# A change to a kernel

A Trainium2 kernel in raw Bass. Each change is traced through the code before it is run; then its result is given, and at the end why.

## The inputs

The reference program's inputs, by name, type and shape:

~~~text
L0_attn_hidden_states: float32 [4, 256, 256]
L0_attn_w_qkv: float32 [768, 256]
L0_attn_q_norm_w: float32 [256]
L0_attn_k_norm_w: float32 [256]
L0_attn_w_o: float32 [256, 256]
L0_ffn_w_up_q: int32 [1024, 256]
L0_ffn_w_up_scale: float32 [1024, 4]
L0_ffn_b_up: float32 [1024]
L0_ffn_w_up_lora_a: float32 [256, 16]
L0_ffn_w_up_lora_b: float32 [16, 1024]
L0_ffn_w_down_q: int32 [256, 1024]
L0_ffn_w_down_scale: float32 [256, 16]
L0_ffn_b_down: float32 [256]
L0_ffn_w_down_lora_a: float32 [1024, 16]
L0_ffn_w_down_lora_b: float32 [16, 256]
L1_attn_W_xproj: float32 [160, 256]
L1_attn_b_xproj: float32 [160]
L1_attn_W_dt: float32 [256, 128]
L1_attn_b_dt: float32 [256]
L1_attn_A_log: float32 [256, 16]
L1_ffn_ln1_w: float32 [256]
L1_ffn_ln2_w: float32 [256]
L1_ffn_Wq: float32 [256, 4096]
L1_ffn_Wk: float32 [256, 512]
L1_ffn_Wv: float32 [256, 512]
L1_ffn_Wo: float32 [4096, 256]
L1_ffn_Wr: float32 [256, 32]
L1_ffn_expert_bias: float32 [32]
L1_ffn_Wg: float32 [32, 256, 128]
L1_ffn_Wu: float32 [32, 256, 128]
L1_ffn_Wd: float32 [32, 128, 256]
L1_ffn_Wsg: float32 [256, 128]
L1_ffn_Wsu: float32 [256, 128]
L1_ffn_Wsd: float32 [128, 256]
~~~

## The kernel

This version passes the check below. Parts that the changes do not touch are left out, as marked.

~~~python
from contextlib import ExitStack
import numpy as np
import concourse.bass as bass
from concourse import mybir
F32 = mybir.dt.float32
F32R = mybir.dt.float32r
BF16 = mybir.dt.bfloat16
I32 = mybir.dt.int32
ALU = mybir.AluOpType
ACT = mybir.ActivationFunctionType
AX = mybir.AxisListType
ds = bass.ds
P = 128
B, S, D = 4, 256, 256
# ... lines 15 to 24 left out
DR, NS = 128, 16
NH1, KVH1, HD1 = 32, 4, 128
REP1 = NH1 // KVH1
# ... lines 28 to 43 left out
class Norm:
    def __init__(self, core, tag, sb, eps, weight=None, twice=None, rms=False, plain=None, z=None):
# ... lines 46 to 61 left out
    def vector(self, dve, x, arrived=None, meanwhile=None):
        own = self.count = Count(dve, self.own)
        halves = [slice(h * TH, (h + 1) * TH) for h in range(2)]
        for h, ts in enumerate(halves):
# ... lines 66 to 73 left out
            if self.rms:
                own.add(dve.tensor_tensor(self.ve2[:, ts], self.mv[:, ts, 0], self.mv[:, ts, 0], ALU.mult))
# ... lines 76 to 83 left out
        if self.twice is not None:
            for h, ts in enumerate(halves):
                dve.wait_ge(self.rstd_ready, h + 1)
                own.add(dve.tensor_tensor(self.ve2[:, ts], self.rs[:, ts], self.rs[:, ts], ALU.mult))
                own.settle()
                own.add(dve.tensor_tensor(self.ve2[:, ts], self.ve2[:, ts], self.mv[:, ts, 1], ALU.mult))
# ... lines 90 to 92 left out
        for h, ts in enumerate(halves):
            if self.twice is not None:
                dve.wait_ge(self.rstd_ready, 2 + h + 1)
                own.add(dve.tensor_tensor(self.rs2[:, ts], self.rs2[:, ts], self.rs[:, ts], ALU.mult))
# ... lines 97 to 99 left out
            for t in range(h * TH, (h + 1) * TH):
                if self.rms:
                    ins = dve.tensor_scalar(self.y[:, t, :], x[:, t, :], scale[:, t:t + 1], None, ALU.mult)
                else:
                    ins = dve.tensor_scalar(self.y[:, t, :], x[:, t, :], self.mv[:, t, 0:1], scale[:, t:t + 1],
                                            ALU.subtract, ALU.mult)
                ins.then_inc(self.normed, 1)
        self.low(dve)
        if self.z is not None:
            for t in range(NT):
                own.add(dve.tensor_scalar(self.z[:, t, :], x[:, t, :], self.mv[:, t, 0:1], self.rs[:, t:t + 1],
                                          ALU.subtract, ALU.mult))
        own.settle()
    def low(self, dve):
        for n, (half, k) in enumerate((h, k) for h in range(2) for k in range(KD)):
# ... lines 115 to 119 left out
            elif self.weight is not None:
                dve.scalar_tensor_tensor(self.c.xt_l[:, k, cols], bank, self.weight[:, k:k + 1],
                                         f(self.c.xt_h[:, k, cols]), ALU.mult, ALU.subtract).then_inc(self.lo_ready, 1)
# ... lines 123 to 152 left out
        sb = lambda name, shape, dt: ctx.enter_context(nc.sbuf_tensor(name, shape, dt))
        self.psum = ctx.enter_context(nc.psum_tensor("psum", [P, 8, 512], F32))
# ... lines 155 to 163 left out
        sb = lambda name, shape, dt: ctx.enter_context(self.nc.sbuf_tensor(name, shape, dt))
# ... lines 165 to 167 left out
def windowed_attention(core, x_in, w_qkv_t, q_norm_w, k_norm_w, w_o_t, consts, ffn):
    nc, sem, psum = core.nc, core.sem, core.psum
    QK = 2 * D
    BANDS = 3 * P
    FH = P // HD0
    scope, sb = core.stage()
    with scope:
# ... lines 175 to 185 left out
        mask = sb("mask", [P, BANDS], BF16)
# ... lines 187 to 199 left out
        sums = sb("sums", [P, 4, 2], F32)
        rden = sb("rden", [P, 4, 2], F32)
        prob = norm.y[:].rearrange("p t n -> p (t n)")[:, 0:4 * BANDS].rearrange("p (j n) -> p j n", j=4)
        pt = sb("pt", [P, 2, BANDS], F32)
# ... lines 204 to 227 left out
        rden_ready = sem("a_denominators_inverted")
# ... lines 229 to 234 left out
        QKB, VB, TURNB = (4, 5), (6, 7), (0, 1, 2, 3)
# ... lines 236 to 238 left out
        def items(b, first, last, more):
            for s in range(first, last):
                if s % 2 == 0 and (more or s + 2 < last):
                    yield "scores", b + (s + 2) // NH0, (s + 2) % NH0 // 2
                if more or s < FH:
                    at = b + (s + FH) // NH0, (s + FH) % NH0 // FH * 4
                    if 1 <= s % FH <= 4:
                        yield "stage_qk", at[0], at[1] + s % FH - 1
                    if s % FH == 4:
                        yield "stage_v", at[0], at[1] // 4
                if s % 2 == 0:
                    yield "softmax", b + s // NH0, s % NH0
                    yield "softmax", b + s // NH0, s % NH0 + 1
                    yield "divide", b + s // NH0, s % NH0
                    if more or s + 2 < last:
                        yield "peak", b + (s + 2) // NH0, (s + 2) % NH0 // 2
                    yield "divide", b + s // NH0, s % NH0 + 1
                if s >= 1:
                    yield "turn", b + (s - 1) // NH0, (s - 1) % NH0
                if s >= 2:
                    yield "values", b + (s - 2) // NH0, (s - 2) % NH0
                if s >= 2 and (s - 2) % FH == FH - 1:
                    yield "finish", b + (s - 2) // NH0, (s - 2) % NH0 // FH
        def run(eng, does):
            def all_of(work):
                for kind, b, n in work:
                    if kind in does:
                        does[kind](b, n)
            all_of([("scores", 0, 0), ("peak", 0, 0), *items(0, 0, 2, True)])
            with eng.Fori(0, B - 1) as b:
                all_of(items(b, 2, NH0 + 2, True))
            all_of(items(B - 1, 2, NH0, False))
            j = NH0 - 1
            all_of([("turn", B - 1, j), ("values", B - 1, j - 1), ("values", B - 1, j), ("finish", B - 1, 1)])
        with nc.Block() as block:
            @block.sync
            def _(sp):
# ... lines 276 to 280 left out
                for n, w in enumerate((q_norm_w, k_norm_w)):
                    sp.dma_start(norm_w[:, n, :], w.rearrange("(a n) -> a n", a=1).to_broadcast([P, D]))\
# ... lines 283 to 289 left out
            def _(act):
# ... lines 291 to 315 left out
                def softmax(b, j):
                    n, p = j // 2, j % 2
                    act.wait_ge(max_ready, NH0 // 2 * b + (n + 1))
                    for i, cols in enumerate((slice(0, P), slice(P, BANDS))):
                        bank = psum[:, SCORE + j % 4, i * S:i * S + (i + 1) * P]
                        act.activation(prob[:, j % 4, cols], bank, ACT.Exp, bias=neg_max[:, n % 2, i, p:p + 1],
                                       accum_out=sums[:, j % 4, i:i + 1]).then_inc(exp_done, 1)
                def turn(b, j):
                    act.wait_ge(p_turned, NH0 * b + (j + 1))
                    act.activation(pt[:, j % 2, :], psum[:, PTURN[j % 2], 0:BANDS], ACT.Copy).then_inc(p_out, 1)
# ... lines 326 to 330 left out
            def _(pool):
# ... lines 332 to 339 left out
                def stage_qk(b, n):
# ... lines 341 to 346 left out
                    pool.tensor_tensor(qs[:, at:at + 2, :], qk_t[:, 0, ft:ft + 1, ds(b * S, S)].to_broadcast([P, 2, S]),
                                       rows.to_broadcast([P, 2, S]), ALU.mult).then_inc(qk_staged, 1)
# ... lines 349 to 370 left out
            def _(dve):
# ... lines 372 to 374 left out
                for t in range(2):
                    for n in range(2):
                        scale = HD0 ** -0.5 if n == 0 else 1.0
                        own.add(dve.scalar_tensor_tensor(cos_w[:, t, n, :], cos_raw[:, t, :], scale, norm_w[:, n, :],
                                                         ALU.mult, ALU.mult))
                        sw, sr, nw = (a.rearrange("p (h c r) -> p h c r", c=2, r=HD0 // 2)
                                      for a in (sin_w[:, t, n, :], sin_raw[:, t, :], norm_w[:, n, :]))
                        for c in range(2):
                            own.add(dve.scalar_tensor_tensor(sw[:, :, c, :], sr[:, :, c, :], scale, nw[:, :, 1 - c, :],
                                                             ALU.mult, ALU.mult))
                own.settle()
                def rope(t):
# ... lines 387 to 390 left out
                    for n in range(2):
                        src = qk[:, t, n * D:(n + 1) * D]
                        scale = rqk[:, 2 * t + n:2 * t + n + 1]
                        dve.scalar_tensor_tensor(part_a[:, t % 2, n * D:(n + 1) * D], src, scale,
                                                 cos_w[:, t % 2, n, :], ALU.mult, ALU.mult)
                        xs, sw, out = (a.rearrange("p (h c r) -> p h c r", c=2, r=HD0 // 2)
                                       for a in (src, sin_w[:, t % 2, n, :], part_b[:, t % 2, n * D:(n + 1) * D]))
                        for c in range(2):
                            ins = dve.scalar_tensor_tensor(out[:, :, c, :], xs[:, :, 1 - c, :], scale,
                                                           sw[:, :, c, :], ALU.mult, ALU.mult)
                    ins.then_inc(parts, 1)
                for t in range(NT + TH):
                    if t < NT:
                        if t % TH == TH - 1:
# ... lines 405 to 407 left out
                            dve.tensor_scalar(msq[:, cols], sumsq[:, cols], 1.0 / D, 1e-6, ALU.mult,
# ... lines 409 to 418 left out
                def divide(b, j):
                    dve.wait_ge(exp_done, 2 * NH0 * b + (2 * j + 2))
                    dve.reciprocal(rden[:, j % 4, :], sums[:, j % 4, :]).then_inc(rden_ready, 1)
                    dve.wait_ge(rden_ready, NH0 * b + (j + 1))
                    for i, cols in enumerate((slice(0, P), slice(P, BANDS))):
                        at = prob[:, j % 4, cols]
                        ins = dve.tensor_scalar(at, at, rden[:, j % 4, i:i + 1], None, ALU.mult)
# ... lines 426 to 436 left out
            def _(pe):
# ... lines 438 to 481 left out
                def turn(b, j):
                    pe.wait_ge(p_normed, NH0 * b + (j + 1))
                    for i in range(3):
                        ins = pe.transpose(psum[:, PTURN[j % 2], i * P:(i + 1) * P], prob[:, j % 4, i * P:(i + 1) * P],
                                           core.ident[:])
                    ins.then_inc(p_turned, 1)
                def values(b, j):
# ... lines 489 to 502 left out
                run(pe, dict(scores=scores, turn=turn, values=values))
# ... lines 504 to 512 left out
class FfnWeights:
# ... lines 514 to 521 left out
    def load(self, sp):
        for (q_t, scale_t), q, s in zip(self.given, (self.up_q, self.down_q), (self.up_s, self.down_s)):
            sp.dma_start(q.bitcast(I32), q_t.rearrange("(k p) n -> p k n", p=P)).then_inc(self.loaded, 16)
            blocks = P // self.BLOCK
            for n in range(scale_t.shape[0]):
                k, h = n // blocks, n % blocks
                sp.dma_start(s[h * self.BLOCK:(h + 1) * self.BLOCK, k, :],
                             scale_t[n:n + 1, :].to_broadcast([self.BLOCK, s.shape[2]])).then_inc(self.loaded, 16)
    def dequantize(self, pool):
        pool.wait_ge(self.loaded, 16 * sum(1 + scale_t.shape[0] for _, scale_t in self.given))
        for n, (q, s) in enumerate(((self.up_q, self.up_s), (self.down_q, self.down_s))):
            pool.tensor_scalar(q, q.bitcast(I32), -7.5, None, ALU.add).then_inc(self.less, 1)
            pool.wait_ge(self.less, n + 1)
            pool.tensor_tensor(s, q, s, ALU.mult).then_inc(self.scaled, 1)
def quantized_ffn(core, ffn, b_up, up_lora_a_t, up_lora_b, b_down, down_lora_a_t, down_lora_b):
    nc, sem, psum = core.nc, core.sem, core.psum
    UPC = FF // 512
    scope, sb = core.stage()
    with scope:
# ... lines 541 to 565 left out
        with nc.Block() as block:
# ... lines 567 to 572 left out
            def _(act):
                for to, given in ((bias_down, b_down.rearrange("(a n) -> a n", a=1).to_broadcast([P, D])),
# ... lines 575 to 666 left out
def selective_scan(core, w_xproj_t, b_xproj, w_dt_t, b_dt, a_log, b_rows, attention):
    nc, sem, psum = core.nc, core.sem, core.psum
    STEPS = KD * NS
    BBUF = 4
    scope, sb = core.stage()
    with scope:
# ... lines 673 to 722 left out
        TURNB, YB = (0, 2), (4, 6)
        with nc.Block() as block:
            @block.sync
            def _(sp):
                with nc.allow_non_contiguous_dma(reason="biases"):
                    for to, given in (
# ... lines 729 to 732 left out
                            (bias_c[:], b_xproj[DR + NS:].rearrange("(a n) -> a n", a=1).to_broadcast([P, NS])),
# ... lines 734 to 739 left out
                for n in range(NS):
                    if n >= BBUF:
                        sp.wait_ge(driven, KD * (n - BBUF + 1))
                    sp.dma_start(b_all[:, n % BBUF, :], b_rows[n:n + 1, :].to_broadcast([P, T]))\
# ... lines 744 to 746 left out
            def _(pool):
# ... lines 748 to 766 left out
                for at in range(STEPS):
# ... lines 768 to 773 left out
                    pool.tensor_tensor(drive[:, k, :], u[:, k, :], b_all[:, n % BBUF, :], ALU.mult).then_inc(driven, 1)
            @block.scalar
            def _(act):
# ... lines 777 to 791 left out
                for k in range(KD):
                    act.wait_ge(soft, k + 1)
                    act.activation(t1[:, k, :], t1[:, k, :], ACT.Exp, scale=-1.0).then_inc(soft, 1)
                act.activation(a_neg[:], a_raw[:], ACT.Exp).then_inc(a_ready, 1)
# ... lines 796 to 801 left out
                def decays(at):
# ... lines 803 to 808 left out
                    act.activation(decay[:, k, :, 1:S], src[:, :, 1:S], ACT.Exp,
# ... lines 810 to 820 left out
                for at in range(STEPS):
                    if at + 1 < STEPS:
# ... lines 823 to 825 left out
                weigh(STEPS - 1)
            @block.vector
            def _(dve):
# ... lines 829 to 831 left out
                dve.tensor_tensor(c_cols[:], psum[:, CB, 0:NT * NS].rearrange("p (t n) -> p t n", t=NT),
                                  bias_c[:].rearrange("p (t n) -> p t n", t=1).to_broadcast([P, NT, NS]), ALU.add)\
# ... lines 834 to 839 left out
                dve.tensor_scalar(a_neg[:], a_neg[:], -1.0, None, ALU.mult).then_inc(a_ready, 1)
# ... lines 841 to 852 left out
                for k in range(KD):
# ... lines 854 to 856 left out
                    dve.tensor_tensor(u[:, k, :], dt[:, k, :], norm_f[:, k, :], ALU.mult).then_inc(dt_ready, 1)
                for at in range(STEPS):
# ... lines 859 to 863 left out
                    dve.tensor_tensor_scan(h[:, k, :], decay[:, k, :, :].rearrange("p b s -> p (b s)"), drive[:, k, :],
                                           0.0, ALU.mult, ALU.add).then_inc(scanned, 1)
                for k in range(KD):
                    dve.wait_ge(summed, STEPS - KD + k + 1)
# ... lines 868 to 873 left out
            def _(pe):
# ... lines 875 to 894 left out
                    ins.then_inc(r_done, 1)
                pe.wait_ge(r_lo, 2)
                pe.wait_ge(c_ready, 1)
                for k in range(KD):
                    for c in range(2):
                        cols = slice(c * HALF, (c + 1) * HALF)
                        ins = product(pe, psum[:, DTB[2 * k + c], :], (wdt_h[:, k * P:(k + 1) * P], wdt_l[:, k * P:(k + 1) * P]),
                                      (dtr_h[:, cols], dtr_l[:, cols]))
                    ins.then_inc(dt_done, 1)
                def turn(at):
                    n, k = at // KD, at % KD
                    pe.wait_ge(scanned, at + 1)
                    if n >= 1:
                        pe.wait_ge(c_scaled, at - KD + 1)
                    for t in range(NT):
                        ins = pe.transpose(psum[:, TURNB[k] + t // TH, (t % TH) * P:(t % TH + 1) * P],
                                           h[:, k, t * P:(t + 1) * P], core.ident[:])
                    ins.then_inc(h_turned, 1)
                def add(at):
                    n, k = at // KD, at % KD
                    pe.wait_ge(c_scaled, at + 1)
                    for c in range(2):
                        ins = pe.matmul(psum[:, YB[k] + c, :], core.ident[:], scaled[:, k, c * TH:(c + 1) * TH, :],
                                        start=n == 0, stop=n == NS - 1, skip_group_check=True)
                    ins.then_inc(summed, 1)
                for at in range(STEPS):
                    turn(at)
                    if at >= 1:
                        add(at - 1)
                add(STEPS - 1)
class AttentionWeights:
    def __init__(self, core, wq, wk, wv, wo):
        self.given = wq, wk, wv, wo
        part = lambda n, k: core.early[:, n, :].rearrange("p (k n) -> p k n", k=k)
        self.wq, self.wo, self.wkv = part(0, KD), part(1, REP1), core.early[:, 2, 0:2 * KD * HD1]\
            .rearrange("p (k n) -> p k n", k=KD)
        self.loaded = core.sem("attention_weights_loaded")
    def load(self, sp, g):
        wq, wk, wv, wo = self.given
        for to, src in ((self.wkv[:, :, 0:HD1], wk.rearrange("(k p) n -> p k n", p=P)[:, :, ds(g * HD1, HD1)]),
                        (self.wkv[:, :, HD1:], wv.rearrange("(k p) n -> p k n", p=P)[:, :, ds(g * HD1, HD1)]),
                        (self.wq, wq.rearrange("(k p) n -> p k n", p=P)[:, :, ds(g * REP1 * HD1, REP1 * HD1)]),
                        (self.wo, wo.rearrange("(h p) n -> p h n", p=P)[:, ds(g * REP1, REP1), :])):
            sp.dma_start(to, src).then_inc(self.loaded, 16)
def causal_attention(core, z, ln1_w, weights_in, consts):
    nc, sem, psum = core.nc, core.sem, core.psum
    STEPS, BANDS, QB = B * REP1, 3 * P, 4
    QC = QB * HD1
    scope, sb = core.stage()
    with scope:
        ln_w = sb("ln1_w", [P, KD], F32)
        norm = Norm(core, "ln3", sb, 1e-5, weight=ln_w, twice=1e-5, z=z)
        wq_raw, wkv_raw, wo_raw = weights_in.wq, weights_in.wkv, weights_in.wo
        wq_h, wq_l = (sb(f"wq_{n}", [P, 2 * KD, REP1 * HD1], F32R) for n in "hl")
        wkv_h, wkv_l = (sb(f"wkv_{n}", [P, 2 * KD, 2 * HD1], F32R) for n in "hl")
        wo_h, wo_l = (sb(f"wo1_{n}", [P, 2 * REP1, D], F32R) for n in "hl")
        tables = sb("rope1", [P, 2, 2, 2, HD1], F32)
        mask = sb("causal", [P, P], F32)
        part_a = sb("r_part_a", [P, 2, QC], F32)
        part_b = sb("r_part_b", [P, 2, QC], F32)
        qr = sb("qr", [P, 2, QC], F32)
        kr = sb("kr", [P, 2, HD1], F32)
        q_0 = sb("q1_0", [P, 2, QB, P], F32)
        q_h, q_l = (sb(f"q1_{n}", [P, 2, QB, P], F32R) for n in "hl")
        k_0 = sb("k1_0", [P, 2, P], F32)
        k_h, k_l = (sb(f"k1_{n}", [P, 2, S], F32R) for n in "hl")
        v_h, v_l = (sb(f"v1_{n}", [P, 2, HD1], F32R) for n in "hl")
        v_1 = sb("v1_1", [P, 2, HD1], F32)
# ... lines 963 to 969 stand in the diff
        loaded_c = sem("d_constants_loaded")
        loaded_w = weights_in.loaded
        tables_own = sem("d_tables_written")
        w_hi = sem("d_weights_high")
        w_ready = sem("d_weights_split")
        projected = sem("d_projected")
        parts = sem("d_rope_parts")
        roped = sem("d_roped")
        v_hi = sem("d_v_high")
        qk_turned = sem("d_qk_turned")
        qk_hi = sem("d_qk_high")
        qk_lo = sem("d_qk_low")
        scored = sem("d_scored")
        masked = sem("d_masked")
        max_ready = sem("d_max_ready")
        exp_done = sem("d_exp_done")
        rden_ready = sem("d_denominator_inverted")
        p_normed = sem("d_probs_normed")
        first_out = sem("d_plain_copied")
        p_turned = sem("d_probs_turned")
        p_hi = sem("d_probs_high")
        p_lo = sem("d_probs_low")
        pv_done = sem("d_pv_done")
        o_hi = sem("d_output_high")
        o_lo = sem("d_output_low")
        wo_done = sem("d_projected_out")
        z_added = sem("d_z_added")
        PROJB, TURNB, SCOREB, PTURNB, PVB, WOB = (0, 1), 2, (3, 4), 5, 6, 7
        def q_index(g, m, i):
            return 20 * g + (5 * (m // 2) + 1 + i if m % 2 == 0 else 5 * (m // 2) + 3 + i)
        def kv_index(g, b):
            return 20 * g + 5 * b
        def turn_index(g, m, c):
            return 20 * g + 5 * (m // 2) + ((1, 2), (3, 4))[m % 2][c]
        def k_turn_index(g, b):
            return 20 * g + 5 * b
        def known(value, limit):
            return isinstance(value, int) and value < limit
        def ahead(g, m):
            return (g, m) if m < 2 * B else (g + 1, m - 2 * B)
        def ahead_b(g, b):
            return (g, b) if b < B else (g + 1, b - B)
        PIECE = 512
        PIECES = KD * 2 + 1 + REP1 // 2
        def weight_piece(n):
            if n < 2 * KD:
                return wq_h, wq_l, wq_raw, n // 2, 1, slice(n % 2 * PIECE, (n % 2 + 1) * PIECE)
            if n == 2 * KD:
                return wkv_h, wkv_l, wkv_raw, 0, KD, slice(0, 2 * HD1)
            return wo_h, wo_l, wo_raw, 2 * (n - 2 * KD - 1), 2, slice(0, D)
        def schedule(g, first, end, last):
            for n in range(first, end):
                at = lambda k: (g + (n + k) // STEPS, (n + k) % STEPS)
                own = not last or n < STEPS
                (gg, s), more = at(0), own and (not last or n // REP1 + 1 < B)
                b, r = s // REP1, s % REP1
                if own and (not last or n + 1 < STEPS):
                    yield "scores", *at(1)
                if own:
# ... lines 1029 to 1050 stand in the diff
                    yield "weights", gg + 1, (s - 6) // 2
        FIRST = [("kv", 0, 0), ("q", 0, 0, 0), ("q", 0, 0, 1), ("turn_k", 0, 0), ("turn_q", 0, 0, 0),
                 ("turn_q", 0, 0, 1), ("q", 0, 1, 0), ("q", 0, 1, 1), ("scores", 0, 0), ("peak", 0, 0)]
        def run(eng, does):
            def all_of(work):
# ... lines 1056 to 1065 stand in the diff
                with nc.allow_non_contiguous_dma(reason="a norm's weights"):
                    sp.dma_start(ln_w[:], ln1_w.rearrange("(k p) -> p k", p=P)).then_inc(loaded_c, 16)
                for n, name in enumerate(("cos1", "sin1")):
                    sp.dma_start(tables[:, 1, n, :, :], consts[name].rearrange("(t p) n -> p t n", p=P))\
                        .then_inc(loaded_c, 16)
                sp.dma_start(mask[:], consts["causal_mask"]).then_inc(loaded_c, 16)
                with sp.Fori(1, KVH1) as g:
                    sp.wait_ge(w_ready, 2 * g)
                    weights_in.load(sp, g)
            @block.scalar
            def _(act):
                def weights(g, piece):
                    hi, _, raw, row, rows, cols = weight_piece(piece)
                    if piece == 0:
                        act.wait_ge(loaded_w, 64 * g + 64)
                    act.activation(hi[:, ds((g & 1) * raw.shape[1] + row, rows), cols], raw[:, row:row + rows, cols],
                                   ACT.Copy).then_inc(w_hi, 1)
                for piece in range(PIECES):
                    weights(0, piece)
                act.wait_ge(loaded_c, 16 * 4)
                norm.scalar(act)
                def turn_q(g, m, c):
                    act.wait_ge(qk_turned, turn_index(g, m, c) + 1)
                    bank = psum[:, TURNB, :].rearrange("p (h t n) -> p h t n", h=2, t=2)
                    act.activation(q_0[:, m % 2, 2 * c:2 * c + 2, :], bank[:, :, 0, :], ACT.Copy).then_inc(first_out, 1)
                    act.activation(q_h[:, m % 2, 2 * c:2 * c + 2, :], bank[:, :, 1, :], ACT.Copy).then_inc(qk_hi, 1)
                def turn_k(g, b):
                    act.wait_ge(qk_turned, k_turn_index(g, b) + 1)
                    act.activation(k_0[:, b % 2, :], psum[:, TURNB, 0:P], ACT.Copy).then_inc(first_out, 1)
                    act.activation(k_h[:, b % 2, :], psum[:, TURNB, 0:S], ACT.Copy).then_inc(qk_hi, 1)
                def kv(g, b):
                    act.wait_ge(projected, kv_index(g, b) + 1)
                    bank = psum[:, PROJB[0], :].rearrange("p (t n) -> p t n", t=2)
                    act.activation(v_1[:, b % 2, :], bank[:, 1, HD1:], ACT.Copy).then_inc(first_out, 1)
                    act.activation(v_h[:, b % 2, :], bank[:, 0, HD1:], ACT.Copy).then_inc(v_hi, 1)
# ... lines 1101 to 1107 stand in the diff
                    act.wait_ge(p_turned, STEPS * g + (s + 1))
                    act.activation(pt_1[:, s % 2, :], psum[:, PTURNB, S:BANDS], ACT.Copy).then_inc(first_out, 1)
                    act.activation(pt_h[:, s % 2, :], psum[:, PTURNB, 0:S], ACT.Copy).then_inc(p_hi, 1)
                def values(g, s):
                    act.wait_ge(pv_done, STEPS * g + (s + 1))
                    act.activation(ot_h[:, s % 2, :], psum[:, PVB, 0:S], ACT.Copy).then_inc(o_hi, 1)
                run(act, dict(turn_q=turn_q, turn_k=turn_k, kv=kv, softmax=softmax, turn_probs=turn_probs, values=values,
                              weights=weights))
            @block.gpsimd
            def _(pool):
                def weights(g, piece):
                    hi, lo, raw, row, rows, cols = weight_piece(piece)
                    where = ds((g & 1) * raw.shape[1] + row, rows)
                    src = raw[:, row:row + rows, cols]
                    pool.wait_ge(w_hi, PIECES * g + (piece + 1))
                    ins = pool.tensor_tensor(lo[:, where, cols], src, f(hi[:, where, cols]), ALU.subtract)
                    if piece in (2 * KD, PIECES - 1):
                        ins.then_inc(w_ready, 1)
                for piece in range(2):
                    weights(0, piece)
                norm.gpsimd(pool)
                for piece in range(2, PIECES):
                    weights(0, piece)
                def q(g, m, i):
                    pool.wait_ge(parts, q_index(g, m, i) + 1)
                    before = turn_index(g, m - 1, 1) if m else k_turn_index(g, 0) - 1
                    if not known(before, 0):
                        pool.wait_ge(qk_turned, before + 1)
                    slot = q_index(0, m, i) % 2
                    pool.tensor_tensor(qr[:, i, :], part_a[:, slot, :], part_b[:, slot, :], ALU.add).then_inc(roped, 1)
                def kv(g, b):
                    index = kv_index(g, b)
                    pool.wait_ge(parts, index + 1)
                    slot = kv_index(0, b) % 2
                    cols = slice(0, 2 * HD1)
                    pool.tensor_tensor(kr[:].rearrange("p t n -> p (t n)"), part_a[:, slot, cols], part_b[:, slot, cols],
                                       ALU.add).then_inc(roped, 1)
# ... lines 1145 to 1151 stand in the diff
            @block.vector
            def _(dve):
                norm.vector(dve, core.x)
                dve.wait_ge(loaded_c, 16 * 4)
                dve.tensor_scalar(tables[:, 0], tables[:, 1], HD1 ** -0.5, None, ALU.mult).then_inc(tables_own, 1)
                dve.wait_ge(tables_own, 1)
                def rope(slot, src, kind, t, heads):
                    cos, sin = ((tables[:, kind, n, t:t + 1, :] if t is not None else tables[:, kind, n, :, :])
                                .to_broadcast([P, heads, HD1]) for n in range(2))
                    a, b = (x[:, slot, 0:heads * HD1].rearrange("p (h n) -> p h n", h=heads) for x in (part_a, part_b))
                    dve.tensor_tensor(a, src, cos, ALU.mult)
                    for c in range(2):
                        lo, hi = slice(c * HD1 // 2, (c + 1) * HD1 // 2), slice((1 - c) * HD1 // 2, (2 - c) * HD1 // 2)
                        ins = dve.tensor_tensor(b[:, :, lo], src[:, :, hi], sin[:, :, lo], ALU.mult)
                    return ins
                def q(g, m, i):
                    index = q_index(g, m, i)
                    dve.wait_ge(projected, index + 1)
                    if not known(index, 2):
                        dve.wait_ge(roped, index - 1)
                    rope(q_index(0, m, i) % 2, psum[:, PROJB[i], :].rearrange("p (h n) -> p h n", h=QB), 0, i, QB)\
                        .then_inc(parts, 1)
                def kv(g, b):
                    index = kv_index(g, b)
                    dve.wait_ge(v_hi, B * g + (b + 1))
                    if not known(index, 2):
                        dve.wait_ge(roped, index - 1)
                    bank = psum[:, PROJB[0], :].rearrange("p (t n) -> p t n", t=2)
                    dve.tensor_tensor(v_l[:, b % 2, :], bank[:, 0, HD1:], f(v_h[:, b % 2, :]), ALU.subtract)
                    rope(kv_index(0, b) % 2, bank[:, :, 0:HD1], 1, None, 2).then_inc(parts, 1)
                def turn_q(g, m, c):
                    dve.wait_ge(qk_hi, turn_index(g, m, c) + 1)
                    at = q_h[:, m % 2, 2 * c:2 * c + 2, :]
                    bank = psum[:, TURNB, :].rearrange("p (h t n) -> p h t n", h=2, t=2)
                    dve.tensor_tensor(q_l[:, m % 2, 2 * c:2 * c + 2, :], bank[:, :, 1, :], f(at),
                                      ALU.subtract).then_inc(qk_lo, 1)
                def turn_k(g, b):
                    dve.wait_ge(qk_hi, k_turn_index(g, b) + 1)
                    dve.tensor_tensor(k_l[:, b % 2, :], psum[:, TURNB, 0:S], f(k_h[:, b % 2, :]),
                                      ALU.subtract).then_inc(qk_lo, 1)
                def peak(g, s):
                    dve.wait_ge(scored, STEPS * g + (s + 1))
                    at = psum[:, SCOREB[s % 2], :].rearrange("p (c n) -> p c n", c=2)[:, :, 0:P]
                    dve.tensor_tensor(at, at, mask[:].rearrange("p (c n) -> p c n", c=1).to_broadcast([P, 2, P]),
                                      ALU.add).then_inc(masked, 1)
                    dve.wait_ge(masked, STEPS * g + (s + 1))
                    for i, cols in enumerate((slice(0, P), slice(P, BANDS))):
                        ins = dve.tensor_reduce(neg_max[:, s % 2, i:i + 1], psum[:, SCOREB[s % 2], cols], AX.X, ALU.max,
                                                negate=True)
                    ins.then_inc(max_ready, 1)
                def turn_probs(g, s):
                    dve.wait_ge(p_hi, STEPS * g + (s + 1))
                    dve.tensor_tensor(pt_l[:, s % 2, :], psum[:, PTURNB, 0:S], f(pt_h[:, s % 2, :]),
                                      ALU.subtract).then_inc(p_lo, 1)
                def softmax(g, s):
                    dve.wait_ge(exp_done, 2 * STEPS * g + (2 * s + 2 + 4))
                    dve.reciprocal(rden[:, s % 2, :], sums[:, s % 2, :]).then_inc(rden_ready, 1)
                def values(g, s):
                    dve.wait_ge(o_hi, STEPS * g + (s + 1))
                    dve.tensor_tensor(ot_l[:, s % 2, :], psum[:, PVB, 0:S], f(ot_h[:, s % 2, :]),
                                      ALU.subtract).then_inc(o_lo, 1)
                def project_out(g, s):
                    if s % REP1 != REP1 - 1:
                        return
                    b = s // REP1
                    dve.wait_ge(wo_done, B * g + (b + 1))
                    dve.wait_ge(z_added, B * g + (b + 1))
                    at = z[:, 2 * b:2 * b + 2, :]
                    dve.tensor_tensor(at, psum[:, WOB, :].rearrange("p (t n) -> p t n", t=2), at, ALU.add)\
                        .then_inc(z_added, 1)
                run(dve, dict(q=q, kv=kv, turn_q=turn_q, turn_k=turn_k, peak=peak, turn_probs=turn_probs,
                              softmax=softmax, values=values, project_out=project_out))
            @block.tensor
            def _(pe):
                norm.tensor(pe)
                for half in range(2):
                    norm.ready(pe, half)
                pe.sem_inc(exp_done, 4)
                pe.sem_inc(z_added, B)
                pe.sem_inc(p_lo, 1)
                pe.sem_inc(o_lo, 1)
                def q(g, m, i):
                    before = bank_user_before(q_index(g, m, i), m, i)
                    bank = psum[:, PROJB[i], :]
                    if not known(before, 0):
                        pe.wait_ge(parts, before + 1)
                    if m == 0 and i == 0:
                        pe.wait_ge(w_ready, 2 * g + 1)
                    b = m // 2
                    for k in range(KD):
                        where = ds((g & 1) * KD + k, 1)
                        cols = slice((m % 2) * QC, (m % 2 + 1) * QC)
                        ins = product(pe, bank, core.xt(k, slice(b * S + i * P, b * S + (i + 1) * P)),
                                      (wq_h[:, where, cols], wq_l[:, where, cols]), k == 0, k == KD - 1)
                    ins.then_inc(projected, 1)
                def bank_user_before(index, m, i):
                    if i == 1:
                        return index - (2 if m % 2 == 1 else 3)
                    return index - (2 if m % 2 == 1 else 1)
                def kv(g, b):
                    index = kv_index(g, b)
                    if not known(index, 1):
                        pe.wait_ge(parts, index - 2 + 1)
                    pe.wait_ge(w_ready, 2 * g + 1)
                    for i in range(2):
                        for k in range(KD):
                            where = ds((g & 1) * KD + k, 1)
                            ins = product(pe, psum[:, PROJB[0], i * 2 * HD1:(i + 1) * 2 * HD1],
                                          core.xt(k, slice(b * S + i * P, b * S + (i + 1) * P)),
                                          (wkv_h[:, where, :], wkv_l[:, where, :]), k == 0, k == KD - 1)
                    ins.then_inc(projected, 1)
                def turn_q(g, m, c):
                    index = turn_index(g, m, c)
                    pe.wait_ge(roped, q_index(g, m, 1) + 1)
                    pe.wait_ge(qk_lo, index)
                    for hh in range(2):
                        for i in range(2):
                            head = 2 * c + hh
                            ins = pe.transpose(psum[:, TURNB, hh * S + i * P:hh * S + (i + 1) * P],
                                               qr[:, i, head * HD1:(head + 1) * HD1], core.ident[:])
                    ins.then_inc(qk_turned, 1)
                def turn_k(g, b):
                    index = k_turn_index(g, b)
                    pe.wait_ge(roped, kv_index(g, b) + 1)
                    if not known(index, 1):
                        pe.wait_ge(qk_lo, index)
                    for i in range(2):
                        ins = pe.transpose(psum[:, TURNB, i * P:(i + 1) * P], kr[:, i, :], core.ident[:])
                    ins.then_inc(qk_turned, 1)
                def scores(g, s):
                    b, h = s // REP1, s % REP1
                    m, c = 2 * b + h // QB, (h % QB) // 2
                    pe.wait_ge(qk_lo, turn_index(g, m, c) + 1)
                    pe.wait_ge(exp_done, 2 * STEPS * g + (2 * s + 2))
                    bank = psum[:, SCOREB[s % 2], :]
                    first, second = bank[:, 0:P], bank[:, P:BANDS]
                    pe.matmul(first, q_0[:, m % 2, h % QB, :], k_0[:, b % 2, :], start=True, stop=True,
                              skip_group_check=True)
                    ins = product(pe, second, (q_h[:, m % 2, h % QB, :], q_l[:, m % 2, h % QB, :]),
                                  (k_h[:, b % 2, :], k_l[:, b % 2, :]), True, True, True)
                    ins.then_inc(scored, 1)
                def turn_probs(g, s):
# ... lines 1294 to 1300 stand in the diff
                    b = s // REP1
                    pe.wait_ge(p_lo, STEPS * g + (s + 2))
                    pe.wait_ge(o_lo, STEPS * g + (s + 1))
                    product(pe, psum[:, PVB, 0:S], (v_h[:, b % 2, :], v_l[:, b % 2, :]),
                            (pt_h[:, s % 2, :], pt_l[:, s % 2, :]), True, False, True)
                    pe.matmul(psum[:, PVB, P:S], v_1[:, b % 2, :], pt_1[:, s % 2, :], start=False, stop=True,
                              skip_group_check=True).then_inc(pv_done, 1)
                def project_out(g, s):
                    b, h = s // REP1, s % REP1
                    pe.wait_ge(o_lo, STEPS * g + (s + 2))
                    if s == 0:
                        pe.wait_ge(w_ready, 2 * g + 2)
                    if h == 0:
                        pe.wait_ge(z_added, B * g + (b + B))
                    where = ds((g & 1) * REP1 + h, 1)
                    for i in range(2):
                        ins = product(pe, psum[:, WOB, i * D:(i + 1) * D],
                                      (ot_h[:, s % 2, i * P:(i + 1) * P], ot_l[:, s % 2, i * P:(i + 1) * P]),
                                      (wo_h[:, where, :], wo_l[:, where, :]), h == 0 and i == 0, h == REP1 - 1, True)
                    if h == REP1 - 1:
                        ins.then_inc(wo_done, 1)
                run(pe, dict(q=q, kv=kv, turn_q=turn_q, turn_k=turn_k, scores=scores, turn_probs=turn_probs,
                             values=values, project_out=project_out))
def experts(core, z, ln2_w, w_router, bias, w_gate, w_up, w_down, shared_gate, shared_up, shared_down, out):
    nc, sem, psum = core.nc, core.sem, core.psum
    scope, sb = core.stage()
    SHARED = NE
    with scope:
        ln_w = sb("ln2_w", [P, KD], F32)
        norm = Norm(core, "ln4", sb, 1e-5, weight=ln_w, rms=True)
        wr_raw = sb("wr_raw", [P, KD, NE], F32)
        wr_h, wr_l = (sb(f"wr_{n}", [P, KD, NE], F32R) for n in "hl")
        bias_sb = sb("bias_sb", [P, NE], F32)
        score = sb("score", [P, NT, NE], F32)
        biased = sb("biased", [P, NT, NE], F32)
        top = sb("top", [P, NT, TOPK], F32)
        rest = sb("rest", [P, NT, NE], F32)
        total = sb("total", [P, NT], F32)
        weight = sb("weight", [P, NE + 1, NT], F32)
        raw = sb("raw", [P, 2, 3, KD * FI], F32)
        gu_h, gu_l = (sb(f"gu_{n}", [P, 2, 2, KD, FI], F32R) for n in "hl")
        wd_h, wd_l = (sb(f"wd_{n}", [P, 2, D], F32R) for n in "hl")
        silu = sb("silu", [P, 2, HALF], F32)
        hid = sb("hid", [P, 2, HALF], F32)
        hid_h, hid_l = (sb(f"hid_{n}", [P, 2, T], F32R) for n in "hl")
        loaded_c = sem("e_constants_loaded")
        loaded = [sem(f"e_expert_loaded_{j}") for j in range(2)]
        wr_own = sem("e_router_high")
        wr_ready = sem("e_router_split")
        logits = sem("e_logits")
        sig = sem("e_scores")
        gu_hi = sem("e_gate_up_high")
        gu_ready = sem("e_gate_up_split")
        wd_hi = sem("e_down_high")
        wd_ready = sem("e_down_split")
        gu_done = sem("e_gate_up_done")
        silu_done = sem("e_silu_done")
        hid_ready = sem("e_hidden_ready")
        hid_hi = sem("e_hidden_high")
        hid_lo = sem("e_hidden_low")
        down_done = sem("e_down_done")
        added = sem("e_added")
        stored = sem("e_stored")
        GATEB, UPB, DOWNB = 0, 2, 4
        def run(eng, step):
            step(0, 0)
            step(1, 1)
            with eng.Fori(1, NE // 2) as i:
# ... lines 1369 to 1371 left out
        with nc.Block() as block:
            @block.sync
            def _(sp):
# ... lines 1375 to 1377 left out
                sp.dma_start(bias_sb[:], bias.rearrange("(a n) -> a n", a=1).to_broadcast([P, NE])).then_inc(loaded_c, 16)
# ... lines 1379 to 1460 left out
            def _(dve):
# ... lines 1462 to 1468 left out
                own.add(dve.tensor_tensor(biased[:], score[:],
                                          bias_sb[:].rearrange("p (t e) -> p t e", t=1).to_broadcast([P, NT, NE]), ALU.add))
# ... lines 1471 to 1479 left out
                own.add(dve.tensor_tensor(score[:], score[:], biased[:], ALU.mult))
# ... lines 1481 to 1483 left out
                own.add(dve.reciprocal(total[:], total[:]))
                own.settle()
                own.add(dve.tensor_tensor(weight[:, 0:NE, :], score[:].rearrange("p t e -> p e t"),
                                          total[:].rearrange("p (e t) -> p e t", e=1).to_broadcast([P, NE, NT]), ALU.mult))
                own.settle()
                def add(e, t):
# ... lines 1490 to 1493 left out
                    dve.scalar_tensor_tensor(core.x[:, t, :], src, scale, core.x[:, t, :], ALU.mult, ALU.add)\
                        .then_inc(added, 1)
                def step(e, j):
                    for c in range(2):
# ... lines 1498 to 1500 left out
                        dve.tensor_tensor(hid[:, c, :], psum[:, UPB + c, :], silu[:, c, :], ALU.mult)\
# ... lines 1502 to 1556 left out
        core = Core(nc, ctx)
# ... lines 1558 to 1616 left out
~~~

## The check

Each version is built for the chip and then run in the instruction-level simulator with its race detector on. The run must end, and the outputs must be finite and agree with the reference within bounds. A version can fail by a data race, a semaphore race, a deadlock, NaN or inf, wrong values, a read of memory that it has not written, or a refusal by the build. The simulator fills memory that was never written with NaN and refuses most reads of bytes that still belong to an earlier tile.

## Change 1, to the kernel above

~~~diff
--- before.py
+++ after.py
@@ -963,7 +963,7 @@
         neg_max = sb("neg_max1", [P, 2, 2], F32)
         sums = sb("sums1", [P, 2, 2], F32)
         rden = sb("rden1", [P, 2, 2], F32)
-        prob = sb("prob1", [P, 2, BANDS], F32)
+        prob = sb("prob1", [P, 4, BANDS], F32)
         pt_h, pt_l = (sb(f"pt1_{n}", [P, 2, S], F32R) for n in "hl")
         pt_1 = sb("pt1_1", [P, 2, P], F32)
         ot_h, ot_l = (sb(f"ot1_{n}", [P, 2, S], F32R) for n in "hl")
@@ -1029,22 +1029,22 @@
                     yield "softmax", *at(0)
                 if own and (not last or n + 1 < STEPS):
                     yield "peak", *at(1)
-                if n >= 1 and (not last or n < STEPS + 1):
-                    yield "turn_probs", *at(-1)
+                if n >= 2 and (not last or n < STEPS + 2):
+                    yield "turn_probs", *at(-2)
                 if own and r in (1, 2):
                     yield "turn_q", gg, 2 * b + 1, r - 1
-                if more and r == 4:
+                if more and r == 5:
                     yield "turn_k", *ahead_b(gg, b + 1)
-                if more and r in (5, 6):
-                    yield "turn_q", *ahead(gg, 2 * b + 2), r - 5
-                if n >= 2 and (not last or n < STEPS + 2):
-                    yield "values", *at(-2)
-                if n >= 3:
-                    yield "project_out", *at(-3)
-                if more and r == 1:
+                if more and r in (6, 7):
+                    yield "turn_q", *ahead(gg, 2 * b + 2), r - 6
+                if n >= 3 and (not last or n < STEPS + 3):
+                    yield "values", *at(-3)
+                if n >= 4:
+                    yield "project_out", *at(-4)
+                if more and r == 2:
                     yield "kv", *ahead_b(gg, b + 1)
-                if more and r in (2, 3):
-                    yield "q", *ahead(gg, 2 * b + 2), r - 2
+                if more and r in (3, 4):
+                    yield "q", *ahead(gg, 2 * b + 2), r - 3
                 if more and r in (6, 7):
                     yield "q", *ahead(gg, 2 * b + 3), r - 6
                 if not last and 6 <= s < 6 + 2 * PIECES and s % 2 == 0:
@@ -1056,10 +1056,10 @@
                 for kind, *what in work:
                     if kind in does:
                         does[kind](*what)
-            all_of([*FIRST, *schedule(0, 0, 3, False)])
+            all_of([*FIRST, *schedule(0, 0, 4, False)])
             with eng.Fori(0, KVH1 - 1) as g:
-                all_of(schedule(g, 3, STEPS + 3, False))
-            all_of(schedule(KVH1 - 1, 3, STEPS + 3, True))
+                all_of(schedule(g, 4, STEPS + 4, False))
+            all_of(schedule(KVH1 - 1, 4, STEPS + 4, True))
         with nc.Block() as block:
             @block.sync
             def _(sp):
@@ -1101,7 +1101,7 @@
                 def softmax(g, s):
                     act.wait_ge(max_ready, STEPS * g + (s + 1))
                     for i, cols in enumerate((slice(0, P), slice(P, BANDS))):
-                        act.activation(prob[:, s % 2, cols], psum[:, SCOREB[s % 2], cols], ACT.Exp,
+                        act.activation(prob[:, s % 4, cols], psum[:, SCOREB[s % 2], cols], ACT.Exp,
                                        bias=neg_max[:, s % 2, i:i + 1],
                                        accum_out=sums[:, s % 2, i:i + 1]).then_inc(exp_done, 1)
                 def turn_probs(g, s):
@@ -1145,7 +1145,7 @@
                 def softmax(g, s):
                     pool.wait_ge(rden_ready, STEPS * g + (s + 1))
                     for i, cols in enumerate((slice(0, P), slice(P, BANDS))):
-                        at = prob[:, s % 2, cols]
+                        at = prob[:, s % 4, cols]
                         ins = pool.tensor_tensor(at, at, rden[:, s % 2, i:i + 1].to_broadcast([P, (i + 1) * P]), ALU.mult)
                     ins.then_inc(p_normed, 1)
                 run(pool, dict(q=q, kv=kv, softmax=softmax, weights=weights))
@@ -1294,7 +1294,7 @@
                     pe.wait_ge(p_normed, STEPS * g + (s + 1))
                     pe.wait_ge(p_lo, STEPS * g + (s + 1))
                     for i in range(3):
-                        ins = pe.transpose(psum[:, PTURNB, i * P:(i + 1) * P], prob[:, s % 2, i * P:(i + 1) * P],
+                        ins = pe.transpose(psum[:, PTURNB, i * P:(i + 1) * P], prob[:, s % 4, i * P:(i + 1) * P],
                                            core.ident[:])
                     ins.then_inc(p_turned, 1)
                 def values(g, s):
~~~

### Trace

1. Hunks in order.
 - `prob1` grows from two slots to four, +2*384*4 = 3072 bytes per partition. `sums`, `rden` and `neg_max` stay at two slots.
 - `schedule`: `turn_probs` moves from lag 1 to 2, `values` from 2 to 3, `project_out` from 3 to 4. `turn_k` moves to r=5, `turn_q` of the next pair to r=6,7, `kv` to r=2, `q` of the next pair to r=3,4. `q` for 2b+3 stays at r=6,7.
 - `run`: prologue 0..3, loop body 4..35.
 - ACT, Pool and PE index `prob` by `s % 4`. Semaphore wait values do not change.

2. Counted order of projections. Per b: kv at 5b, then q indices 5b+1..5b+4. The new schedule issues kv(b+1) at r=2, q(2b+2) at 3,4 and q(2b+3) at 6,7, in rising index. Turns: turn_q(2b+1) at r=1,2, turn_k(b+1) at 5, turn_q(2b+2) at 6,7, also rising. The counts match their indices.

3. Are the q and k tiles ready for `scores`? Head 0 of b+1 is scored at r=7, first in that trip, and waits for `turn_index(m,0)+1`; that turn is issued at r=6. Head 2 is scored at the next r=1, after the turn at r=7. Head 4 is scored at r=3, after the turn at r=1. Ready each time.

4. Can Pool stall the ring? Pool `q(2b+3,0)` at r=6 waits for the turn (2b+2,1), which PE now issues at r=7. Before that turn, PE needs `scores` (exp_done through head 6, an ACT matter) and `turn_probs` of head 5. Pool has already normed heads 5 and 6 by then. PE's turn also waits for `roped` of q(2b+2,1), done at r=4, and qk_lo of the previous turn. No cycle appears there.

5. V slots. `kv(b+1)` overwrites slot (b+1)%2, last used by `values` of b-1. At r=2 PE issues values(n-3), head 7 of b-1, and then kv. Matmuls complete in program order by the Trainium skill's TensorE page, so ACT's wait on `projected` for kv covers that read. DVE writes v_l after `v_hi`. Closed.

6. `prob` slots. ACT softmax(n) overwrites the slot of n-4. ACT's preceding trip n-1 ran `turn_probs` for n-3, waiting `p_turned` through n-3. The transposes of n-4 are finished. For n=4, ACT passed turn_probs(0) in trip 2 and turn_probs(1) in trip 3. The four slots are enough.

7. `pt_*` and `ot_*`. turn_probs(s) runs in trip s+2; values(s-2) runs in trip s+1, earlier on PE. values(s) runs in trip s+3; project_out(s-2) runs in trip s+2. Two slots remain enough. `neg_max[n%2]`: scores(n) waits exp_done 2n+2, less the initial 4, so 2n-2 exps, steps 0..n-2. The reader n-2 is done. Closed too.

8. `sums[:, n%2]`: ACT softmax(n) overwrites what DVE reciprocal(n-2) read. ACT waits `max_ready` n+1 from peak(n). On DVE, peak(n) in trip n-1 follows reciprocal(n-1), and the peak first waits on a semaphore; the DVE queue is FIFO and peak(n)'s input scores(n) itself required earlier exps. The path keeps its old order, as no entry between these was moved.

9. `rden[:, n%2]`: DVE writes it with
 `dve.wait_ge(exp_done, 2 * STEPS * g + (2 * s + 2 + 4))` then `dve.reciprocal(rden[:, s % 2, :], ...)`.
 Pool reads it in `pool.tensor_tensor(at, at, rden[:, s % 2, i:i + 1]...)`, then increments `p_normed`. Does anything order reciprocal(n) behind Pool's softmax(n-2)?
 - Old chain: ACT softmax(n) followed ACT turn_probs(n-2), which waited `p_turned` n-1; PE's transposes waited `p_normed` n-1. Exp(n) therefore came after Pool's reads of n-2, and DVE waited for exp(n).
 - New chain: ACT before softmax(n) has run only turn_probs(n-3). That gives `p_normed` n-2, steps 0..n-3. Step n-2 is not covered.

10. First trips by hand. DVE trip 2 waits exp_done >= 10, which is PE's 4 plus exps of steps 0,1,2, then writes rden slot 0. Pool reads slot 0 in softmax(0), after rden_ready >= 1.
 - ACT up to softmax(2): softmax(0); softmax(1); turn_q(0,1,0), waiting qk_turned 4. No turn_probs yet, as it begins in trip 2 after softmax.
 - That PE turn waits roped >= q_index(0,1,1)+1 = 5. Pool's q(0,1,1) is in `FIRST`, before Pool softmax(0), so it says nothing about softmax(0).
 - PE scores(1) and scores(2) wait only for qk_lo and exp_done.
 - DVE trips 0 and 1: softmax, peak, turn_q; none waits on p_normed.
 So ACT, PE and DVE can all reach reciprocal(2) with Pool still reading rden slot 0.

11. Could another route close it later? For n=3, ACT has passed turn_probs(0) only, and the needed reader is Pool softmax(1). ACT turn_q(0,1,1) in trip 2 again depends on `roped` 5. DVE kv(0,1) in trip 2 waits roped >= index-1 = 4, also from `FIRST`. Still open. A middle trip, n=13 (r=5): DVE q(4,1) at r=4 has index 7 and waits roped >= 6, met by kv(0,1) in Pool trip 10, whereas the reader is softmax(11). ACT reached turn_probs(10). Open. The last trips keep the same lags, so they are no better.

12. Weights. Slot (g+1)&1 of wo was last used by project_out(g-1,31), now in trip s=3 of g; the pieces start at s=6. The loop body 4..35 pairs with the prologue 0..3, and the last call stops turn_probs, values and project_out at step 31. These close.

13. Weighing. The four-slot `prob` rewrite itself is sound and no deadlock was found. Lengthening the `turn_probs` lag, however, removed the only order between Pool's reads of the two-slot `rden` and DVE's rewrite two steps later. It is met at step 2 of the first group, and the missing order does not depend on timing for a race detector. A damaged value would come only if Pool were really late. The forecast is a data race on `rden1`.

Verdict before the run: it fails with a data race (chance of passing: 6 in 100).

### Result

The version failed with a data race.

~~~text
RaceCondition: Single-core race (core 0)
WRITE(rden1) without proper synchronization with prior op READ(rden1) which is Pool instruction #158, but this WRITE is only synchronized with Pool instructions through #157.
Prior Instruction I-4668 :  PL TensorTensor wait:S[d_denominator_inverted]>=1 out=[dt.float32@prob1_set:[[1536, 128], [1, 128]]] in=[dt.float32@prob1_set:[[1536, 128], [1, 128]], dt.float32@rden1_set:[[4, 128], [0, 128]]] op=AluOpType.mult 
Current Instruction I-5332 : DVE Reciprocal wait:S[d_exp_done]>=10 out=[dt.float32@rden1_set:[[4, 128], [1, 2]]] in=[dt.float32@sums1_set:[[4, 128], [1, 2]]]  update:S[d_denominator_inverted]++1
~~~

## Trying a fix

Steps 9 and 10 found it: Pool instruction #158, softmax(0) with `d_denominator_inverted` at 1, reads `rden1` slot 0; reciprocal(2), waiting `d_exp_done` >= 10, rewrites it knowing Pool only through #157. `rden` must follow `prob` to four slots, keeping the longer lag.

~~~diff
--- before.py
+++ after.py
@@ -963,5 +963,5 @@
         neg_max = sb("neg_max1", [P, 2, 2], F32)
         sums = sb("sums1", [P, 2, 2], F32)
-        rden = sb("rden1", [P, 2, 2], F32)
+        rden = sb("rden1", [P, 4, 2], F32)
         prob = sb("prob1", [P, 4, BANDS], F32)
         pt_h, pt_l = (sb(f"pt1_{n}", [P, 2, S], F32R) for n in "hl")
@@ -1147,5 +1147,5 @@
                     for i, cols in enumerate((slice(0, P), slice(P, BANDS))):
                         at = prob[:, s % 4, cols]
-                        ins = pool.tensor_tensor(at, at, rden[:, s % 2, i:i + 1].to_broadcast([P, (i + 1) * P]), ALU.mult)
+                        ins = pool.tensor_tensor(at, at, rden[:, s % 4, i:i + 1].to_broadcast([P, (i + 1) * P]), ALU.mult)
                     ins.then_inc(p_normed, 1)
                 run(pool, dict(q=q, kv=kv, softmax=softmax, weights=weights))
@@ -1206,5 +1206,5 @@
                 def softmax(g, s):
                     dve.wait_ge(exp_done, 2 * STEPS * g + (2 * s + 2 + 4))
-                    dve.reciprocal(rden[:, s % 2, :], sums[:, s % 2, :]).then_inc(rden_ready, 1)
+                    dve.reciprocal(rden[:, s % 4, :], sums[:, s % 2, :]).then_inc(rden_ready, 1)
                 def values(g, s):
                     dve.wait_ge(o_hi, STEPS * g + (s + 1))
~~~

Reciprocal(n) now replaces the value of n-4. Its exps follow ACT turn_probs(n-3), whose transposes waited for Pool through step n-3, so the old read is covered; 32 steps keep the slots aligned across groups. No wait or count changes, and 16 bytes per partition are added. `sums` and `neg_max` keep their order at two slots. The remaining risk is a second fault in the moved schedule that this race hid. Chance of passing: 88 in 100.

The patched version passed the check.

The run confirms that four `rden` slots remove the race and that the remaining schedule is clean in the simulator; the patched version was not run on a chip. The patch cures the fault: writer and reader now use four slots, adding no wait and giving up no overlap or part of the change. It spends 16 bytes per partition. `sums` and `neg_max` pass at two slots, so no other place needs mending. Four slots are not the only way, as "must" before the patch suggests: a wait of DVE on `p_normed` through step n-2 ahead of reciprocal(n) would also order the pair (not run).

## Why change 1 failed

The rule comes from the message: a write must be synchronized with the earlier reader of the same bytes. Before the change, the wait on `p_turned` in ACT's `turn_probs(n-2)` protected `rden`, because it stood ahead of `softmax(n)`.

A chip can be harmed too (not run): the Trainium skill's overview says the engines run in parallel and synchronize only through semaphores. If Pool is late, it scales step n-2 by another step's denominators.

The trace in hindsight. The forecast was right. Steps 9 and 10 decided it and hold: 9 compared the old and new chains, and 10 reached the exact pair.

Step 11 is false in its middle trip: "DVE q(4,1) at r=4 has index 7 and waits roped >= 6, met by kv(0,1)". With m=4, i=1, `q_index` gives 5*2+1+1 = 12; the wait is `roped` >= 11, met by kv(0,2), index 10. Pool does that in trip 10, before softmax(11), so this wait still closes nothing.

To carry over. When a consumer such as `turn_probs` is moved later and not every buffer that its wait protected is deepened, recount every other ring that relied on its wait, here `rden`, for which last reader the remaining waits still cover.
